# A change to a kernel

A Trainium2 kernel in raw Bass. Each change is traced through the code before it is run; then its result is given, and at the end why.

## The inputs

From the reference program:

~~~python
kernel_name = 'mk_seq_preln_d1_jaxref_r4_5c19c4'
~~~

The reference program's inputs, by name, type and shape:

~~~text
L0_attn_x: float32 [16, 512, 512]
L0_attn_Wq: float32 [256, 512]
L0_attn_Wk: float32 [256, 512]
L0_attn_Wv: float32 [512, 512]
L0_attn_Wog: float32 [512, 512]
L0_attn_Wig: float32 [8, 512]
L0_attn_big: float32 [8]
L0_attn_Wfg: float32 [8, 512]
L0_attn_bfg: float32 [8]
L0_attn_gamma: float32 [8, 64]
L0_attn_Wout: float32 [512, 512]
L0_ffn_w1: float32 [2048, 512]
L0_ffn_b1: float32 [2048]
L0_ffn_w2: float32 [512, 2048]
L0_ffn_b2: float32 [512]
~~~

## The kernel

This version passes the check below. Parts that the changes do not touch are left out, as marked.

~~~python
from contextlib import ExitStack
import concourse.bass as bass
from concourse import mybir
F32 = mybir.dt.float32
F16 = mybir.dt.float16
I32 = mybir.dt.int32
ALU = mybir.AluOpType
ACT = mybir.ActivationFunctionType
AX = mybir.AxisListType
P = 128
# ... lines 11 to 17 stand in the diff
TINY = 2.0 ** -100
HI, LO = 0, 1
def at(b, per, k):
    return b * per + k
class Chain:
    def __init__(self, b, per):
        self.b, self.per, self.n = b, per, 0
    def next(self):
        self.n += 1
        assert self.n <= self.per, self.n
        return at(self.b, self.per, self.n)
DVE_L, DVE_A = 3, 6 + 2 + 4 * 5 + 4 + 2
POOL_A = 4
def block_program(nc, x, Wq, Wk, Wv, Wog, Wig, big, Wfg, bfg, gamma, Wout, w1, b1, w2, b2, out):
    B, S, D = x.shape
    QK, DV_ALL = Wq.shape[0], Wv.shape[0]
    NH, DHV = gamma.shape
    DQ = QK // NH
    FF = w1.shape[0]
    T = S // P
    KD = D // P
    NF = FF // P
    HG = NH * DQ // P
    H4 = NH // HG
    VA = DHV + 1
    GATE_F = 32
    GROWS = GATE_F + NH
    ROW_C, ROW_EM, ROW_G = range(3)
    STACK = 2 * 32 + NH
    UNITS = FF * D // (P * D)
    LATE = S - P
    G_V, G_QK, G_O, G_OUT = range(4)
    C_V, C_QK, C_O, C_OUT = (g * D for g in range(4))
    W_GATE, W_V, W_QK, W_O, W_OUT, W_GELU, GAMMA = range(7)
    EARLY, LATER = slice(W_GATE, W_QK), slice(W_QK, GAMMA)
    assert (T, KD, HG, QK, DV_ALL) == (4, 4, 2, 256, D)
    U_GATE, U_V, U_K, U_Q, U_O, U_S = 0, 1, 2, 4, 6, 10
    U_Y = U_S + NH // 2
    X_PAIRS = (U_Y, U_Y)
    PA_USES = U_Y + T
    PS_USES = (1 + HG, 2 + HG)
    F_V, F_KEYS, F_SCORES = range(3)
    PS_FILLS = F_SCORES + HG
    U_F1, U_F2 = 0, NF
    U_T2 = -KD
    PF_USES = NF + T
    U_V2, U_GT, U_U = 0, 2, 3
    U_H = U_U + T - 1
    PH_USES = U_H + T
    gate_r = nc.dram_tensor("gate_r", (B, NH, S), F32, kind="Internal").ap()
    gate_w = nc.dram_tensor("gate_w", (B, NH, LATE), F32, kind="Internal").ap()
    with ExitStack() as ctx:
        def sb(name, shape, dt=F32):
            return ctx.enter_context(nc.sbuf_tensor(name, shape, dt))
        def pb(name):
            return ctx.enter_context(nc.psum_tensor(name, [P, 2, 512], F32))
        def sem(name):
            return ctx.enter_context(nc.semaphore(name))
        wT = sb("wT", [P, 2, KD, 4 * D], F16)
        wgT = sb("wgT", [P, KD, 2, P // 2], F16)
        w1T = sb("w1T", [P, KD, FF], F16)
        w2T = sb("w2T", [P, NF, D], F16)
        b1c = sb("b1c", [P, NF])
        b2r = sb("b2r", [P, D])
# ... lines 82 to 88 stand in the diff
        bound = sb("bound", [P, 7])
        floor2 = sb("floor2", [P, 6])
        wscale = sb("wscale", [P, 6])
        winv = sb("winv", [P, 6])
        gcol = sb("gcol", [P, KD])
        split_scale = sb("split_scale", [P, 2])
        evac = sb("evac", [P, 6])
        asum1, asum2 = sb("asum1", [P, UNITS // 2]), sb("asum2", [P, KD])
        w12 = sb("w12", [P, 4, 2])
        xin = sb("xin", [P, T, D])
        xres = sb("xres", [P, T, D])
        x1b = sb("x1b", [P, T, D])
        xT = sb("xT", [P, 2, T, KD, P], F16)
        hoT = sb("hoT", [P, T, 2, KD, P], F16)
        x2T = sb("x2T", [P, 2, T, KD, P], F16)
        qT = sb("qT", [P, HG, S])
        kT = sb("kT", [P, HG, S])
        qw = sb("qw", [P, HG, LATE])
        fcol = sb("fcol", [P, HG, T - 1])
        vaug = sb("vaug", [P, T, NH, VA])
        sig = sb("sig", [P, T, D])
        dec = sb("dec", [P, NH, S])
        ktok = sb("ktok", [P, T - 1, QK])
        cst = sb("cst", [P, T - 1, HG, VA])
        g32 = sb("g32", [P, 2, S])
        gT = sb("gT", [P, 2, NF, S], F16)
        stack = sb("stack", [STACK, S])
        gtok = sb("gtok", [P, T, 3, NH])
        stats = sb("stats", [P, T, 6])
        mean, dif, dev, ve, rstd = (sb(n, [P, T]) for n in ("mean", "dif", "dev", "ve", "rstd"))
        den, hsum, hvar, hinv = (sb(n, [P, NH]) for n in ("den", "hsum", "hvar", "hinv"))
        asums, thr, nthr = (w12[:, i, :] for i in (0, 2, 3))
        scratch = cst[:, :, :, :].rearrange("p c g n -> p (c g n)")
        ones, peaks, peak_col = scratch[:, 0:P], scratch[:, P:P + 7], scratch[:, P + 8:P + 9]
        PEAK_COLS = (EARLY, slice(LATER.start, LATER.stop + 1))
        gu, gl = g32[0:NH, 0, :], g32[0:NH, 1, :]
# ... lines 125 to 135 left out
        psh = ctx.enter_context(nc.psum_tensor("psh", [P, H4, 512], F32))
# ... lines 137 to 144 left out
        s_pchain = sem("s_pchain")
# ... lines 146 to 172 left out
        r_loaded = [sem(f"r_loaded{g}") for g in range(HG)]
# ... lines 174 to 176 left out
        pa_free = [sem("pa_free0"), sem("pa_free1")]
        pf_free = [sem("pf_free0"), sem("pf_free1")]
        ps_free = [sem("ps_free0"), sem("ps_free1")]
# ... lines 180 to 191 left out
        masked = sem("masked")
# ... lines 193 to 214 left out
        def pa_done(b, use):
            return pa_taken(b, use) + 1
        def x_index(b, k):
            return k if b == 0 else KD + X_PAIRS[k // 2] + k
        def ps_done(b, n):
            return at(b, PS_USES[n % 2], PS_USES[n % 2] - HG + n // H4 + 1)
        def in_ps(n):
            return n % H4 < 2
        def score_use(n):
            return U_S + 2 * (n // H4) + n % 2
        def score_bank(n):
            return ps[:, n % 2, :] if in_ps(n) else pa[:, score_use(n) % 2, :]
# ... lines 227 to 243 left out
        def per_head(ap, n):
            return ap.rearrange("p (a h) -> p a h", h=H4).unsqueeze(3).to_broadcast([P, HG, H4, n])
        by_bank = psh[:, :, 0:HG * VA].rearrange("p h (a v) -> p a h v", v=VA)
        heads, norms = by_bank[:, :, :, 0:DHV], by_bank[:, :, :, DHV]
        def by_head(ap):
            return ap.rearrange("p (a h v) -> p a h v", a=HG, h=H4)
# ... lines 250 to 261 left out
        def early_w2(n):
            return (dec[:, 0:T, :], dec[:, T:2 * T, :], xres[:, :, :],
# ... lines 264 to 275 left out
        def _(sp):
            sp.dma_start(xin[:, :, :], x[0].rearrange("(t p) d -> p t d", p=P)).then_inc(x_loaded, 16)
            for g, parts in enumerate(((Wv,), (Wq, Wk), (Wog,), (Wout,))):
# ... lines 279 to 283 left out
                if g == G_V:
# ... lines 285 to 287 left out
                    sp.dma_start(gate_bias[0:NH, :], big.unsqueeze(1)).then_inc(s_bias, 16)
                    sp.dma_start(gate_bias[GATE_F:GROWS, :], bfg.unsqueeze(1)).then_inc(s_bias, 16)
# ... lines 290 to 298 left out
            def residual(b, tiles):
                if isinstance(b, int) and b == 0:
                    sp.wait_ge(ps_fill, PS_FILLS)
                    sp.wait_ge(pa_fill, pa_filled(b, score_use(NH - 1)))
# ... lines 303 to 306 left out
            def gate_rows(b):
# ... lines 308 to 314 left out
                for g in range(HG):
                    sp.dma_start(dec[:, g * H4:(g + 1) * H4, :],
                                 gate_r[b, g * H4:(g + 1) * H4, :].rearrange("h s -> (h s)").partition_broadcast(P)
                                 .rearrange("p (h s) -> p h s", s=S)).then_inc(r_loaded[g], 16)
                sp.wait_ge(w_stored, at(b, 16, 16))
                for h in range(H4):
                    for g in range(HG):
                        sp.dma_start(qw[h * DQ:(h + 1) * DQ, g, :],
                                     gate_w[b, g * H4 + h, :].partition_broadcast(DQ)).then_inc(w_loaded, 16)
# ... lines 324 to 344 left out
            def heads_out(b, fb, transposed=None, load=None):
                for j in range(T):
# ... lines 347 to 352 left out
                    if j == T - 1:
                        residual(b, RES_TILES[2])
                    elif fb is not None:
                        store(fb, j, wait=False)
                    sp.dma_start(hoT[:, j, :, :, :].rearrange("p a k c -> p (a k) c"),
                                 head_parts[j % 2].rearrange("p a d -> p (a d)"),
                                 transpose=True).then_inc(hoT_loaded[j], 16)
                if fb is not None:
                    store(fb, T - 1)
            sp.wait_ge(pa_fill, x_index(0, KD - 1) + 1)
            load_x(1)
            gate_rows(0)
            for n in range(4):
                sp.wait_ge(s_tern, 4 * (n + 1))
                sp.dma_start(rows[:, 4 * n:4 * n + 4, :],
                             w2.rearrange("(n p) (c d) -> p n c d", p=P, d=D)[:, n, :, :]).then_inc(s_w12[1][n], 16)
            residual(0, RES_TILES[0])
            residual(0, RES_TILES[1])
            heads_out(0, None, lambda: sp.wait_ge(pa_fill, x_index(1, KD - 1) + 1), lambda: load_x(2))
            for b in range(1, B - 1):
                gate_rows(b)
                transpose_x2(b - 1)
                transpose_x(b + 1)
                heads_out(b, b - 1)
            gate_rows(B - 1)
            transpose_x2(B - 2)
            residual(B - 1, RES_TILES[1])
            heads_out(B - 1, B - 2)
            for t in range(T):
                store(B - 1, t)
            for t in range(T):
                sp.wait_ge(out_stored[t], 16 * B)
        @block.gpsimd
        def _(pool):
            nc.gpsimd.memset(gate_bias[:, :], 0.0)
            nc.gpsimd.memset(peak[:, :], 0.0)
# ... lines 389 to 395 stand in the diff
            nc.gpsimd.memset(half[:, :], -0.5)
# ... lines 397 to 405 stand in the diff
                pool.wait_ge(var1, at(b, 1, 1))
                nc.gpsimd.tensor_tensor(rstd[:, :], ve[:, :], half[:, 0:T], ALU.pow).then_inc(rstd1_ok, 1)
            def ternary_low():
                for u in range(0, UNITS, 2):
                    if u == 0:
                        pool.wait_ge(s_thr, 1)
# ... lines 412 to 425 stand in the diff
                pool.wait_ge(pa_free[U_Q % 2], pa_done(b, U_Q))
                nc.gpsimd.tensor_tensor(qw[:, :, :], qw[:, :, :], qT[:, :, P:S], ALU.mult).then_inc(qw_ok, 1)
            def head_norm(b, j):
                pool.wait_ge(hvar_ok, at(b, T, j + 1))
                nc.gpsimd.tensor_tensor(hinv[:, :], hvar[:, :], half[:, :], ALU.pow).then_inc(pool_a, 1)
                pool.wait_ge(pool_a, at(b, POOL_A, j + 1))
                hc = by_head(cent[j % 2])
                nc.gpsimd.tensor_tensor(hc, hc, per_head(hinv[:, :], DHV), ALU.mult).then_inc(hn_ok, 1)
            def gated_lo(b, j):
                pool.wait_ge(ho_hi, at(b, T, j + 1))
                nc.gpsimd.tensor_tensor(head_parts[j % 2][:, LO, :], cent[j % 2], head_parts[j % 2][:, HI, :],
                                        ALU.subtract).then_inc(ho_lo[j], 1)
            def residual_bias(b, t):
                use = U_Y + t
                pool.wait_ge(pa_free[use % 2], pa_done(b, use))
                if not (isinstance(b, int) and b == 0):
                    pool.wait_ge(out_stored[t], at(b, 16, 0))
                nc.gpsimd.tensor_tensor(x1b[:, t, :], xres[:, t, :], b2r[:, :], ALU.add).then_inc(x1b_ok, 1)
            def layer_norm2(b):
                pool.wait_ge(var2, at(b, 1, 1))
                nc.gpsimd.tensor_tensor(rstd[:, :], ve[:, :], half[:, 0:T], ALU.pow).then_inc(rstd2_ok, 1)
            layer_norm(0)
            def bounds(cols, step):
                n = cols.stop - cols.start
                pool.wait_ge(s_bound, step)
                nc.gpsimd.tensor_tensor(floor2[:, cols], bound[:, cols], half[:, 0:n], ALU.pow).then_inc(s_rbound, 1)
            bounds(EARLY, 1)
            bounds(LATER, 2)
            def sequence(b, ahead):
# ... lines 455 to 461 stand in the diff
                head_norm(b, 0)
                for j in range(1, T):
                    gated_lo(b, j - 1)
                    head_norm(b, j)
                gated_lo(b, T - 1)
                for t in range(T):
                    if t == 1 and b + 2 < B:
                        layer_norm(b + 2)
                    residual_bias(b, t)
                layer_norm2(b)
            sequence(0, True)
            for b in range(1, B - 1):
                sequence(b, True)
            sequence(B - 1, False)
        @block.scalar
        def _(act):
            def sum_squares(g):
                if g == G_V:
                    act.wait_ge(s_const, 1)
                elif g is None:
                    act.wait_ge(s_sums, 1)
                else:
                    act.wait_ge(s_sums, 2)
                if g is None:
                    act.wait_ge(s_wload[4], 32)
                    nc.scalar.activation(sig[0:GROWS, 0, :], th, ACT.Square,
                                         accum_out=peak[0:GROWS, W_GATE:W_GATE + 1]).then_inc(s_sums, 1)
                else:
                    act.wait_ge(s_wload[g], 32 if g == G_QK else 16)
                    nc.scalar.activation(sig[:, :, :], group_rows(g), ACT.Square,
                                         accum_out=peak[:, W_V + g:W_V + g + 1]).then_inc(s_sums, 1)
            def weights_hi(*uses):
                for n in uses:
                    g, k = weight_use(n)
                    act.wait_ge(s_wfill, n + 1)
                    if n in (USES_V[0], USES_QK[0]):
                        act.wait_ge(s_scales, 1 if n == USES_V[0] else 2)
                    if g is None:
                        nc.scalar.activation(wgT[:, :, HI, 0:GROWS], wbank[w_bank(n)][:, 0:KD * GROWS].rearrange("p (k r) -> p k r", r=GROWS),
# ... lines 501 to 560 left out
            def gates(b, fb):
# ... lines 562 to 570 left out
                act.wait_ge(pa_free[U_GATE % 2], pa_done(b, U_GATE))
# ... lines 572 to 595 left out
            def value(b, t):
                if t == 0:
                    act.wait_ge(pa_fill, pa_filled(b, U_V))
                    bank, free = pa[:, U_V % 2, :], pa_free[U_V % 2]
                elif t == 1:
                    act.wait_ge(ps_fill, at(b, PS_FILLS, F_V + 1))
                    bank, free = ps[:, 1, :], ps_free[1]
                else:
                    act.wait_ge(ph_fill, at(b, PH_USES, U_V2 + t - 1))
                    bank, free = ph[:, t - 2, :], ph_free
                nc.scalar.activation(vaug[:, t, :, 0:DHV], bank.rearrange("p (h v) -> p h v", v=DHV),
                                     ACT.Copy, scale=evac[:, W_V:W_V + 1]).then_inc(free, 1)
            def output_gate(b, *ns):
                for n in ns:
                    use = U_O + n
                    act.wait_ge(pa_fill, pa_filled(b, use))
                    nc.scalar.activation(sig[:, n, :], pa[:, use % 2, :], ACT.Copy,
                                         scale=evac[:, W_O:W_O + 1]).then_inc(pa_free[use % 2], 1)
            def sigmoids(b):
                for n in (U_O + 2, U_O + 3):
                    act.wait_ge(pa_free[n % 2], pa_done(b, n))
                nc.scalar.activation(sig[:, :, :], sig[:, :, :], ACT.Sigmoid).then_inc(sig_ok, 1)
            def gate_columns(b):
                act.wait_ge(ph_fill, at(b, PH_USES, U_GT + 1))
                nc.scalar.activation(gtok[:, :, :, :], ph[:, 0, :].rearrange("p (t a h) -> p t a h", t=T, h=32)[:, :, 0:3, 0:NH],
                                     ACT.Copy).then_inc(ph_free, 1)
            def keys(b, *ns):
                for n in ns:
                    use = U_K + n
                    act.wait_ge(pa_fill, pa_filled(b, use))
                    nc.scalar.activation(kT[:, n, :], pa[:, use % 2, :], ACT.Copy,
                                         scale=evac[:, W_QK:W_QK + 1]).then_inc(pa_free[use % 2], 1)
            def queries(b, *ns):
                if 0 in ns:
                    act.wait_ge(r_stored, at(b, 16, 16))
                    act.wait_ge(w_stored, at(b, 16, 16))
                for n in ns:
                    use = U_Q + n
                    act.wait_ge(pa_fill, pa_filled(b, use))
# ... lines 635 to 641 stand in the diff
                    for j in range(T):
                        last = nc.scalar.activation(dec[:, h, tok(j)], dec[:, h, tok(j)], ACT.Exp,
                                                    bias=gtok[:, j, ROW_C, h:h + 1])
                    last.then_inc(d_ok, 1)
            def split2_hi(fb, ks):
                for k in ks:
                    act.wait_ge(pf_fill, pf_filled(fb, U_T2 + k))
                    nc.scalar.activation(x2T[:, HI, :, k, :], by_tile(pf[:, (U_T2 + k) % 2, :]), ACT.Copy,
                                         scale=X_SCALE).then_inc(x2t_hi, 1)
            def gelu(fb, f):
                use = U_F1 + f
                act.wait_ge(pf_fill, pf_filled(fb, use))
                if f >= 2:
                    act.wait_ge(gs_ok, at(fb, NF, f - 1))
                if f == 0:
                    act.wait_ge(gate_act, at(fb, 5, 5))
                nc.scalar.activation(g32[:, f % 2, :], pf[:, use % 2, :], ACT.Gelu, bias=b1c[:, f:f + 1],
                                     scale=1.0 / X_SCALE).then_inc(pf_free[use % 2], 1)
                act.wait_ge(pf_free[use % 2], pf_done(fb, use))
                nc.scalar.activation(gT[:, HI, f, :], g32[:, f % 2, :], ACT.Copy,
                                     scale=wscale[:, W_GELU:W_GELU + 1]).then_inc(g_hi, 1)
            def squares(b, j):
                act.wait_ge(ph_free, at(b, PH_USES, U_H + j + 1))
                nc.scalar.activation(square, cent[j % 2].rearrange("p (a s) -> p a s", a=2), ACT.Square).then_inc(sq_ok, 1)
            def gated_hi(b, j):
                act.wait_ge(gated_ok, at(b, T, j + 1))
                if j >= 2:
                    act.wait_ge(hoT_loaded[j - 2], at(b, 16, 16))
                nc.scalar.activation(head_parts[j % 2][:, HI, :], cent[j % 2], ACT.Copy).then_inc(ho_hi, 1)
            def sequence(b, fb, ahead):
                run_f = fb is not None
                if run_f and ahead:
                    tokens_hi(b + 1)
                gates(b, fb)
                if run_f:
                    keys(b, 1)
# ... lines 678 to 696 left out
                decay(b, 0)
                output_gate(b, 0)
                decay(b, 2)
                output_gate(b, 1)
                decay(b, 4)
                decay(b, 6)
# ... lines 703 to 757 left out
        def _(dve):
# ... lines 759 to 772 left out
            def bounds(cols, step):
# ... lines 774 to 782 left out
                else:
                    setup_step(nc.vector.tensor_copy(bound[:, known], peak_all[:, 0:n]))
                    gelu, wout, gmax = (bound[:, c:c + 1] for c in (W_GELU, W_OUT, GAMMA))
                    setup_step(nc.vector.tensor_scalar(gelu, gelu, float(D), None, ALU.add))
# ... lines 787 to 825 left out
            def thresholds():
                dve.wait_ge(s_abs, 4 + UNITS // 2)
                nc.vector.tensor_reduce(asums[:, 0:1], asum1[:, :], AX.X, ALU.add)
                nc.vector.tensor_reduce(asums[:, 1:2], asum2[:, :], AX.X, ALU.add).then_inc(s_asum, 1)
# ... lines 830 to 833 left out
            def ternary(*units):
                for u in units:
# ... lines 836 to 843 left out
                    nc.vector.scalar_tensor_tensor(tern(u), rows[:, u, :], thr[:, 0:1], low(u), ALU.is_ge,
                                                   ALU.subtract).then_inc(s_tern, 1)
            def ternary2(q):
# ... lines 847 to 854 left out
                nc.vector.scalar_tensor_tensor(tern(u), rows[:, u, :], thr[:, 1:2], low(u), ALU.is_ge,
                                               ALU.subtract).then_inc(s_tern2, 1)
            def mean_var(stats, order, ch):
                nc.vector.tensor_tensor(mean[:, :], stats[:, :, 1], stats[:, :, 4], ALU.add)
                nc.vector.tensor_tensor(dif[:, :], stats[:, :, 1], stats[:, :, 4], ALU.subtract)
                nc.vector.tensor_tensor(dev[:, :], stats[:, :, 2], stats[:, :, 5], ALU.add).then_inc(order, 1)
# ... lines 861 to 863 left out
                nc.vector.tensor_scalar(dev[:, :], dev[:, :], 1.0 / D, LN_EPS, ALU.mult, ALU.add).then_inc(order, 1)
                dve.wait_ge(order, ch.next())
            def norm_stats(b, *tiles):
                xstats = stats if b < 2 else ahead_stats
                for t in tiles:
# ... lines 869 to 871 left out
                    if t == T - 1:
# ... lines 873 to 876 left out
                        nc.vector.tensor_tensor(ve[:, :], dif[:, :], dev[:, :], ALU.add).then_inc(var1, 1)
# ... lines 878 to 882 left out
            def split_lo(b, ks):
                for k in ks:
                    n = x_index(b, k)
                    dve.wait_ge(x_hi, b * KD + k + 1)
                    nc.vector.scalar_tensor_tensor(xT[:, LO, :, k, :], by_tile(pa[:, n % 2, :]), X_SCALE, xT[:, HI, :, k, :],
                                                   ALU.mult, ALU.subtract).then_inc(pa_free[n % 2], 1)
# ... lines 889 to 896 left out
            def gate_decay(b, ch, between):
                dve.wait_ge(gate_lo, at(b, 1, 1))
                nc.vector.tensor_tensor(th, pa[0:GROWS, U_GATE % 2, :], th, ALU.add).then_inc(pa_free[U_GATE % 2], 1)
# ... lines 900 to 907 left out
                nc.vector.tensor_scalar(gu, ge, 1.0, None, ALU.add).then_inc(gate_dve, 1)
# ... lines 909 to 911 left out
                nc.vector.tensor_tensor(gf, gf, ge, ALU.add).then_inc(dve_a, 1)
# ... lines 913 to 916 left out
                nc.vector.tensor_tensor_scan(gu, gf, gi, 0.0, ALU.add, ALU.max).then_inc(gate_dve, 1)
                for j in range(T):
                    last = nc.vector.tensor_tensor_scan(gl[:, tok(j)], one[0:NH, :].to_broadcast([NH, P]), gf[:, tok(j)], 0.0,
                                                        ALU.mult, ALU.add)
# ... lines 921 to 927 left out
                nc.vector.tensor_tensor(ge[:, 0:LATE].rearrange("h (c s) -> h c s", s=P),
                                        th[0:NH, P:S].rearrange("h (c s) -> h c s", s=P),
                                        gu[:, P - 1:LATE:P].unsqueeze(2).to_broadcast(list(chunks)), ALU.add)
                nc.vector.tensor_tensor(gf[:, 0:LATE].rearrange("h (c s) -> h c s", s=P),
                                        stack[0:NH, 0:LATE].rearrange("h (c s) -> h c s", s=P),
                                        th[0:NH, P - 1:LATE:P].unsqueeze(2).to_broadcast(list(chunks)),
                                        ALU.add).then_inc(gate_dve, 1)
                between[1]()
            def split_parts(b, ch, use, whole, halves):
                for n in range(HG):
                    dve.wait_ge(pa_free[(use + n) % 2], pa_done(b, use + n))
# ... lines 939 to 942 left out
            def weigh_keys(b, chunks, src, free):
                n = len(chunks)
                nc.vector.tensor_tensor(ktok[:, chunks[0]:chunks[0] + n, :].rearrange("p c (h d) -> p c h d", d=DQ),
                                        src.rearrange("p (c h d) -> p c h d", c=n, d=DQ),
                                        gtok[:, chunks[0]:chunks[0] + n, ROW_G, :].unsqueeze(3).to_broadcast([P, n, NH, DQ]),
                                        ALU.mult).then_inc(free, 1)
            def keys_first(b):
                dve.wait_ge(ph_free, at(b, PH_USES, U_GT + 1))
                dve.wait_ge(ps_fill, at(b, PS_FILLS, F_KEYS + 1))
                weigh_keys(b, (0, 1), ps[:, 0, :], ps_free[0])
            def keys_last(b):
                dve.wait_ge(ps_fill, at(b, PS_FILLS, F_KEYS + 1))
                weigh_keys(b, (2,), ps[:, 1, 0:QK], ps_free[1])
# ... lines 956 to 958 left out
            def state(b, j):
# ... lines 960 to 966 left out
                for g in range(HG):
                    last = nc.vector.scalar_tensor_tensor(cst[:, j, g, :], cst[:, j - 1, g, :], fcol[:, g, j - 1:j],
                                                          ph[:, g, 0:VA], ALU.mult, ALU.add)
                last.then_inc(ph_free, 1)
            def weigh(b, n):
                if in_ps(n):
                    dve.wait_ge(ps_fill, at(b, PS_FILLS, F_SCORES + n // H4 + 1))
                else:
                    dve.wait_ge(pa_fill, pa_filled(b, score_use(n)))
                dve.wait_ge(d_ok, at(b, NH, n + 1))
                nc.vector.scalar_tensor_tensor(dec[:, n, :], score_bank(n), split_scale[:, 1:2], dec[:, n, :],
                                               ALU.mult, ALU.mult).then_inc((ps_free if in_ps(n) else pa_free)[n % 2], 1)
            def head_stats(b, j, ch):
# ... lines 980 to 984 left out
                den_of = den[:, :].rearrange("p (a h) -> p a h", h=H4)
                nc.vector.tensor_tensor(den_of, norms, gtok[:, j, ROW_EM, :].rearrange("p (a h) -> p a h", h=H4), ALU.max)
                nc.vector.tensor_reduce(hsum[:, :].rearrange("p (a h) -> p a h", h=H4), heads, AX.X,
                                        ALU.add).then_inc(dve_a, 1)
# ... lines 989 to 992 left out
                nc.vector.tensor_scalar(den[:, :], den[:, :], MLSTM_EPS, None, ALU.add).then_inc(dve_a, 1)
# ... lines 994 to 1001 left out
                nc.vector.tensor_reduce(hsum[:, :], square.rearrange("p a (h v) -> p (a h) v", v=DHV), AX.X,
                                        ALU.add).then_inc(dve_a, 1)
# ... lines 1004 to 1006 left out
                nc.vector.scalar_tensor_tensor(hvar[:, :], hsum[:, :], 1.0 / DHV, den[:, :], ALU.mult,
                                               ALU.add).then_inc(hvar_ok, 1)
# ... lines 1009 to 1015 left out
            def residual(b, t, ch):
# ... lines 1017 to 1022 left out
                nc.vector.scalar_tensor_tensor(xres[:, t, :], pa[:, use % 2, :], evac[:, W_OUT:W_OUT + 1], xres[:, t, :],
                                               ALU.mult, ALU.add).then_inc(pa_free[use % 2], 1)
                dve.wait_ge(pa_free[use % 2], pa_done(b, use))
                nc.vector.bn_stats(stats[:, t, :], xres[:, t, :]).then_inc(dve_a, 1)
                dve.wait_ge(dve_a, ch.next())
                if t == T - 1:
                    mean_var(stats, dve_a, ch)
                    nc.vector.tensor_tensor(ve[:, :], dif[:, :], dev[:, :], ALU.add).then_inc(var2, 1)
# ... lines 1031 to 1048 left out
            def result(fb, t):
# ... lines 1050 to 1052 left out
                nc.vector.scalar_tensor_tensor(x1b[:, t, :], pf[:, use % 2, :], winv[:, W_GELU:W_GELU + 1], x1b[:, t, :],
                                               ALU.mult, ALU.add).then_inc(pf_free[use % 2], 1)
            def sequence(b, fb, ahead):
# ... lines 1056 to 1076 left out
                def hidden(*fs):
                    if run_f:
                        for f in fs:
                            gelu_lo(fb, f, b if ahead else None)
                if run_f:
                    if ahead:
# ... lines 1083 to 1169 left out
        def _(pe):
            PARTS = ((HI, HI), (HI, LO), (LO, HI))
            def weights(*uses):
                for n in uses:
# ... lines 1174 to 1179 left out
                    elif k == 0:
# ... lines 1181 to 1223 left out
            def take_pa(b, use):
                count = pa_taken(b, use)
                if not (isinstance(count, int) and count == 0):
                    pe.wait_ge(pa_free[use % 2], count)
# ... lines 1228 to 1234 left out
            def transposes(b, ks):
                for k in ks:
                    n = x_index(b, k)
                    bank = pa[:, n % 2, :]
                    if n >= 2:
                        pe.wait_ge(pa_free[n % 2], n // 2)
# ... lines 1241 to 1245 left out
            def x_ready(b):
                if isinstance(b, int) and b <= 1:
                    for n in (x_index(b, KD - 2), x_index(b, KD - 1)):
                        pe.wait_ge(pa_free[n % 2], n // 2 + 1)
                else:
                    pe.wait_ge(xT_loaded, at(b, 16, -16))
# ... lines 1252 to 1267 left out
            def late_values(b, t):
                if not (isinstance(b, int) and b == 0):
                    pe.wait_ge(ph_free, at(b, PH_USES, 0))
                if t == 1:
                    if not (isinstance(b, int) and b == 0):
                        pe.wait_ge(ps_free[1], at(b, PS_USES[1], 0))
                    bank, fill = ps[:, 1, :], ps_fill
                else:
                    bank, fill = ph[:, t - 2, :], ph_fill
                token_products(bank, xT[:, :, t, :, :], C_V).then_inc(fill, 1)
# ... lines 1278 to 1294 left out
            def key_tokens_all(b):
                for n in range(HG):
                    pe.wait_ge(pa_free[(U_K + n) % 2], pa_done(b, U_K + n))
                if not (isinstance(b, int) and b == 0):
                    pe.wait_ge(ps_free[0], at(b, PS_USES[0], 0))
                    pe.wait_ge(ph_free, at(b, PH_USES, 0))
                pe.wait_ge(ps_free[1], at(b, PS_USES[1], 1))
                key_tokens(0, ps[:, 0, 0:QK])
                key_tokens(1, ps[:, 0, QK:2 * QK])
                key_tokens(2, ps[:, 1, 0:QK]).then_inc(ps_fill, 1)
            def outer(b, j):
                take_ph(b, U_U + j)
                if j == 2:
                    pe.wait_ge(ps_free[1], at(b, PS_USES[1], 2))
                if j == 0:
                    pe.wait_ge(ps_free[0], at(b, PS_USES[0], 1))
                    pe.wait_ge(pa_free[U_V % 2], pa_done(b, U_V))
                    pe.wait_ge(ps_free[1], at(b, PS_USES[1], 1))
                    pe.wait_ge(ph_free, at(b, PH_USES, U_V2 + 2))
                for g in range(HG):
                    for h in range(H4):
                        own = slice(h * DQ, (h + 1) * DQ)
                        last = nc.tensor.matmul(ph[own, g, 0:VA], ktok[:, j, g * P + h * DQ:g * P + (h + 1) * DQ],
                                                vaug[:, j, g * H4 + h, :], start=True, stop=True)
                last.then_inc(ph_fill, 1)
            def scores(b, g):
                heads_of = range(g * H4, (g + 1) * H4)
                for n in heads_of:
                    if not in_ps(n):
                        take_pa(b, score_use(n))
                    else:
                        pe.wait_ge(ps_free[n % 2], ps_done(b, n) - 1)
                if g == 0:
                    pe.wait_ge(kq_split, at(b, 2, 2))
                for j in range(T):
                    for i, (ks, qs) in enumerate(PARTS):
                        for h, n in enumerate(heads_of):
                            rows_of = slice(h * DQ, (h + 1) * DQ)
                            last = nc.tensor.matmul(score_bank(n)[:, tok(j)], k_halves[rows_of, ks, g, tok(j)],
                                                    q_halves[rows_of, qs, g, tok(j)], start=(i == 0), stop=(i == 2))
                            if j == T - 1 and i == 2 and h > 0:
                                last.then_inc(ps_fill if in_ps(n) else pa_fill, 1)
# ... lines 1337 to 1346 stand in the diff
                    for g in range(HG):
                        for h in range(H4):
                            own = slice(h * DQ, (h + 1) * DQ)
                            nc.tensor.matmul(psh[:, h, g * VA:(g + 1) * VA], qw[own, g, tok(j - 1)], cst[own, j - 1, g, :],
                                             start=(g == 0), stop=False, skip_group_check=True)
            def chunk_head(b, j, h):
                g, i = divmod(h, H4)
                last = nc.tensor.matmul(psh[:, i, g * VA:(g + 1) * VA], dec[:, h, tok(j)], vaug[:, j, h, :],
                                        start=(j == 0 and g == 0), stop=(g == HG - 1), skip_group_check=True)
                if h == NH - 1:
                    last.then_inc(ph_fill, 1)
            def project(b, t):
                pe.wait_ge(hoT_loaded[t], at(b, 16, 16))
                tokens(b, U_Y + t, hoT[:, t, :, :, :], C_OUT)
            def transposes2(fb, ks):
                for k in ks:
                    bank = take_pf(fb, U_T2 + k)
                    for t in range(T):
                        if k == 0:
                            pe.wait_ge(xn2_ok, at(fb, T, t + 1))
                        last = nc.tensor.transpose(bank[:, tok(t)], xres[:, t, tok(k)], ident[:, :])
                    last.then_inc(pf_fill, 1)
            def up(fb, f):
                bank = take_pf(fb, U_F1 + f)
                for k in range(KD):
                    if f == 0 and isinstance(fb, int) and fb == B - 1:
                        pe.wait_ge(pf_free[(U_T2 + k) % 2], pf_done(fb, U_T2 + k))
                    elif f == 0 and k == 0:
                        pe.wait_ge(x2T_loaded, at(fb, 16, 16))
                    for part in (HI, LO):
                        last = nc.tensor.matmul(bank, w1T[:, k, tok(f)], x2T[:, part, :, k, :],
                                                start=(k == 0 and part == HI), stop=(k == KD - 1 and part == LO))
                last.then_inc(pf_fill, 1)
            def down(fb, t, fs, b=None, j=None):
                bank = take_pf(fb, U_F2 + t) if fs[0] == 0 else pf[:, (U_F2 + t) % 2, :]
                if j is not None:
                    chunk_state(b, j)
                for f in fs:
                    if t == 0 and (f % 4 == 0 or f >= NF - 4):
                        pe.wait_ge(gs_ok, at(fb, NF, max(f + 1, min(f + 4, NF - 4))))
                    for part in (HI, LO):
                        last = nc.tensor.matmul(bank, gT[:, part, f, tok(t)], w2T[:, f, :],
                                                start=(f == 0 and part == HI), stop=(f == NF - 1 and part == LO),
                                                skip_group_check=True)
                        if f == NF - 1 and part == LO:
                            last.then_inc(pf_fill, 1)
                        if j is not None:
                            chunk_head(b, j, 2 * (f - fs[0]) + part)
            QUARTERS = [range(NF // 4 * i, NF // 4 * (i + 1)) for i in range(4)]
            def sequence(b, fb, ahead):
                def hidden(*fs):
                    if fb is not None:
                        for f in fs:
                            up(fb, f)
                def model(t, *quarters):
                    if fb is not None:
                        for q in quarters:
                            down(fb, t, QUARTERS[q])
                def chunk(j, t, q):
                    if fb is not None:
                        down(fb, t, QUARTERS[q], b, j)
                    else:
                        chunk_state(b, j)
                        for h in range(NH):
                            chunk_head(b, j, h)
                first = fb is None
                def prepare(*uses):
                    if first:
                        weights(*uses)
                if first:
                    weights_ready(USE_GATE)
                gates(b)
                prepare(*USES_QK[0:2])
                if first:
                    weights_ready(*USES_V)
# ... lines 1422 to 1428 stand in the diff
                    if first and t == 0:
                        maxima(3, 1, 2)
                    if t in (0, T - 1):
                        prepare(USES_QK[2 if t == 0 else 3])
                prepare(*USES_O[0:2])
                if first:
                    weights_ready(*USES_QK)
                for n in range(HG):
                    features(b, U_K + n, C_QK + QK + n * P)
                    prepare(USES_O[n + 2])
                gate_columns(b)
                for n in range(HG):
                    features(b, U_Q + n, C_QK + n * P)
                if first:
                    weights_ready(*USES_O)
                key_tokens_all(b)
                for n in range(T):
                    tokens(b, U_O + n, xT[:, :, n, :, :], C_O)
                    if first and n == 1:
                        weight_sums()
                outer(b, 0)
                hidden(0, 1)
                for n in range(NH):
                    if n % H4 == 0:
                        scores(b, n // H4)
                    if first:
                        ternary_transpose(n)
                    hidden(2 + n)
                def between(q):
                    if first:
                        ternary2_transpose(q)
                def transpose_next(*ks):
                    if first:
                        weights_ready(*(USES_OUT[k] for k in ks))
                        transposes(b + 1, ks)
                def weights_out(*ks):
                    if first:
                        used = (score_use(NH - 2), score_use(NH - 1))
                        for k, n in zip(ks, used if ks[0] == 0 else (x_index(b + 1, 0), x_index(b + 1, 1))):
                            pe.wait_ge(pa_free[k % 2], pa_done(b, n) if ks[0] == 0 else n // 2 + 1)
                        weights(*(USES_OUT[k] for k in ks))
                outer(b, 1)
                hidden(10, 11, 12)
                outer(b, 2)
                hidden(13, 14, 15)
                model(0, 0)
                chunk(0, 0, 1)
                weights_out(0, 1)
                between(0)
                model(0, 2, 3)
                chunk(1, 1, 0)
                between(1)
                transpose_next(0, 1)
                model(1, 1, 2)
                chunk(2, 1, 3)
                weights_out(2, 3)
                between(2)
                model(2, 0, 1)
                chunk(3, 2, 2)
                transpose_next(2, 3)
                model(2, 3)
                between(3)
                if first:
# ... lines 1492 to 1506 stand in the diff
            maxima(2, 0, 1)
            transposes(0, (2, 3))
            weights(USE_GATE)
            x_ready(0)
            sequence(0, None, True)
            for b in range(1, B - 1):
                sequence(b, b - 1, True)
            sequence(B - 1, B - 2, False)
            transposes2(B - 1, range(KD))
            for f in range(NF):
                up(B - 1, f)
            for t in range(T):
                down(B - 1, t, range(NF))
_INS = ["x", "Wq", "Wk", "Wv", "Wog", "Wig", "big", "Wfg", "bfg", "gamma", "Wout"]
_FFN = ["w1", "b1", "w2", "b2"]
def kernel(**inputs):
    import numpy as np
    import concourse.bacc as bacc
    from concourse.bass_utils import run_bass_kernel_spmd
    nc = bacc.Bacc("TRN2", target_bir_lowering=False, num_devices=1)
    arrays, args = {}, []
    for name in [f"L0_attn_{n}" for n in _INS] + [f"L0_ffn_{n}" for n in _FFN]:
        a = np.ascontiguousarray(inputs[name])
        arrays[name] = a
        args.append(nc.dram_tensor(name, a.shape, mybir.dt.from_np(a.dtype), kind="ExternalInput").ap())
    shape = inputs["L0_attn_x"].shape
    out = nc.dram_tensor("out", shape, F32, kind="ExternalOutput").ap()
    block_program(nc, *args, out)
    return run_bass_kernel_spmd(nc, [arrays], core_ids=[0]).results[0]["out"]
~~~

## The check

Each version is built for the chip and then run in the instruction-level simulator with its race detector on. The run must end, and the outputs must be finite and agree with the reference within bounds. A version can fail by a data race, a semaphore race, a deadlock, NaN or inf, wrong values, a read of memory that it has not written, or a refusal by the build. The simulator fills memory that was never written with NaN and refuses most reads of bytes that still belong to an earlier tile.

## Change 1, to the kernel above

~~~diff
--- before.py
+++ after.py
@@ -11,7 +11,6 @@
 CAP = 15.0
 MLSTM_EPS = 1e-6
 LN_EPS = 1e-5
-MASKED = -30000.0
 X_SCALE = 2.0 ** 11
 H_SCALE = 2.0 ** 12
 TOP = 2.0 ** 15
@@ -82,7 +81,6 @@
         gate_bias = sb("gate_bias", [GROWS, 1])
         ident = sb("ident", [P, P])
         ident16 = sb("ident16", [P, P], F16)
-        causal = sb("causal", [P, P])
         one = sb("one", [P, 1])
         half = sb("half", [P, NH])
         peak = sb("peak", [P, 7])
@@ -389,7 +387,6 @@
             nc.gpsimd.memset(th, 0.0).then_inc(s_const, 1)
             nc.gpsimd.memset(wgT[:, :, :, :], 0.0)
             nc.gpsimd.memset(ident[:, :], 0.0)
-            nc.gpsimd.memset(causal[:, :], 0.0)
             nc.gpsimd.memset(one[:, :], 1.0)
             nc.gpsimd.memset(stack[:, :], 0.0)
             nc.gpsimd.memset(ones, 1.0)
@@ -397,9 +394,7 @@
             nc.gpsimd.memset(vaug[:, :, :, DHV:VA], 1.0).then_inc(s_pchain, 1)
             pool.wait_ge(s_pchain, 1)
             nc.gpsimd.affine_select(out=ident[:, :], in_=ident[:, :], compare_op=ALU.not_equal, fill=1.0,
-                                    base=0, pattern=[[-1, P]], channel_multiplier=1)
-            nc.gpsimd.affine_select(out=causal[:, :], in_=causal[:, :], compare_op=ALU.is_ge, fill=MASKED,
-                                    base=0, pattern=[[1, P]], channel_multiplier=-1).then_inc(s_pchain, 1)
+                                    base=0, pattern=[[-1, P]], channel_multiplier=1).then_inc(s_pchain, 1)
             pool.wait_ge(s_pchain, 2)
             nc.gpsimd.tensor_copy(ident16[:, :], ident[:, :]).then_inc(s_ident, 1)
             def layer_norm(b):
@@ -412,14 +407,15 @@
                     if u >= 4:
                         pool.wait_ge(s_tern, u - 3)
                     nc.gpsimd.tensor_scalar(low(u), rows[:, u, :], nthr[:, 0:1], None, ALU.is_le).then_inc(s_low[0], 1)
-            def decay(b):
-                for n in range(NH // 2):
-                    if n % 2 == 0:
-                        pool.wait_ge(r_loaded[n // 2], at(b, 16, 16))
-                    rows_of = dec[:, 2 * n:2 * n + 2, :].rearrange("p h (t s) -> p (h t) s", s=P)
-                    nc.gpsimd.tensor_tensor(rows_of, rows_of,
-                                            causal[:, :].unsqueeze(1).to_broadcast([P, 2 * T, P]),
-                                            ALU.add).then_inc(masked, 1)
+            def earlier_only(b, n):
+                for h in (2 * n, 2 * n + 1):
+                    if in_ps(h):
+                        pool.wait_ge(ps_free[h % 2], ps_done(b, h))
+                    else:
+                        pool.wait_ge(pa_free[h % 2], pa_done(b, score_use(h)))
+                rows_of = dec[:, 2 * n:2 * n + 2, :].rearrange("p h (t s) -> p (h t) s", s=P)
+                nc.gpsimd.affine_select(out=rows_of, in_=rows_of, compare_op=ALU.is_ge, fill=0.0, base=0,
+                                        pattern=[[0, 2 * T], [1, P]], channel_multiplier=-1).then_inc(masked, 1)
             def weigh_queries(b):
                 pool.wait_ge(fcol_ok, at(b, 1, 1))
                 pool.wait_ge(pa_free[(U_Q + 1) % 2], pa_done(b, U_Q + 1))
@@ -455,7 +451,6 @@
                 first = isinstance(b, int) and b == 0
                 if first:
                     layer_norm(b + 1)
-                decay(b)
                 if first:
                     ternary_low()
                 weigh_queries(b)
@@ -635,7 +630,8 @@
                     nc.scalar.activation(qT[:, n, :], pa[:, use % 2, :], ACT.Copy,
                                          scale=evac[:, W_GELU:W_GELU + 1]).then_inc(pa_free[use % 2], 1)
             def decay(b, first):
-                act.wait_ge(masked, at(b, NH // 2, first // 2 + 1))
+                if first % H4 == 0:
+                    act.wait_ge(r_loaded[first // H4], at(b, 16, 16))
                 if first == 0:
                     act.wait_ge(ph_free, at(b, PH_USES, U_GT + 1))
                 for h in (first, first + 1):
@@ -1337,10 +1333,7 @@
             def chunk_state(b, j):
                 take_ph(b, U_H + j)
                 if j == 0:
-                    for n in range(2):
-                        pe.wait_ge(ps_free[n], at(b, PS_USES[n], PS_USES[n]))
-                    for n in (NH - 2, NH - 1):
-                        pe.wait_ge(pa_free[n % 2], pa_done(b, score_use(n)))
+                    pe.wait_ge(masked, at(b, NH // 2, NH // 2))
                 if j == 1:
                     pe.wait_ge(qw_ok, at(b, 1, 1))
                 if j > 0:
@@ -1422,7 +1415,7 @@
                 for t in range(T):
                     if t == 0:
                         tokens(b, U_V, xT[:, :, t, :, :], C_V)
-                    else:
+                    elif b != 1:
                         if first and t == 2:
                             pe.wait_ge(s_bound, 2)
                         late_values(b, t)
@@ -1492,15 +1485,22 @@
                     weights_ready(*USES_OUT)
                 project(b, 0)
                 model(3, 0, 1)
+                if first:
+                    x_ready(1)
+                    late_values(1, 1)
                 between(4)
                 project(b, 1)
                 model(3, 2, 3)
+                if first:
+                    late_values(1, 2)
                 between(5)
+                if first:
+                    late_values(1, 3)
                 project(b, 2)
                 between(6)
                 between(7)
                 project(b, 3)
-                if ahead:
+                if ahead and not first:
                     x_ready(b + 1)
             weights(*USES_V)
             transposes(0, (0, 1))
~~~

### Trace

1. Hunks, in order.
 - Constants: `MASKED` removed.
 - SBUF: `causal` ([P, P] F32) removed.
 - Pool setup: the `causal` memset and its `affine_select` are removed; the increment of `s_pchain` moves to the `ident` select.
 - Pool: helper `decay(b)` (waits `r_loaded`, adds the mask to `dec`, increments `masked`) becomes `earlier_only(b, n)` (waits `ps_free`/`pa_free`, selects on `dec`, increments `masked`).
 - Pool `sequence`: the line `decay(b)` is removed.
 - Activation `decay(b, first)`: the wait on `masked` becomes a wait on `r_loaded[first // H4]`.
 - PE `chunk_state`, j == 0: four waits on `ps_free`/`pa_free` become one wait, `masked` at `at(b, NH // 2, NH // 2)`.
 - PE `sequence`, values: `else` becomes `elif b != 1`.
 - PE `sequence`, tail: `x_ready(1)` and `late_values(1, 1..3)` move into block 0; the closing `x_ready(b + 1)` is skipped when first.

2. Sizes. The assert gives T = 4, KD = 4, HG = 2, QK = 256. HG = NH * DQ // P and NH * DQ = QK hold for any NH. `gated_lo` and `chunk_head(b, j, 2 * (f - fs[0]) + part)` over a quarter of NF cover all heads. `hidden(2 + n)` for n in range(NH) followed by `hidden(10, 11, 12)` gives NH = 8. So H4 = 4, NH // 2 = 4, U_Y = 14, and PH_USES = 6 + 4 = 10.

3. Pool setup chain. `s_pchain` reaches 1 with the `vaug` memset, the `ident` select waits for 1 and now raises it to 2, and `wait_ge(s_pchain, 2)` precedes the copy into `ident16`. The increment previously rode on the second select, and the copy needs only the first. Is the copy ordered behind the write of `ident`? Yes: the increment sits on the instruction that writes it. This closes.

4. Do readers of `causal` or `MASKED` remain? The printed reader was Pool `decay`, and it is gone. No other printed line names either. This closes as far as the print goes.

5. Activation `decay(b, first)`. It is called with first = 0, 2, 4, 6. At first = 0 it waits for `r_loaded[0]` to reach 16 in block 0, and at first = 4 for `r_loaded[1]` to reach 16. Each semaphore gets one DMA of 16 per block, filling `dec[:, g * 4:(g + 1) * 4, :]`. The full count of 16 is what the Trainium skill requires before DMA data counts as landed. Heads 2 and 3 follow the first wait, heads 6 and 7 the second. The operand `gtok` is covered by `ph_free` at first == 0. The Exp now writes in place on unmasked rows. Could it overflow in the entries that the mask covered before? That depends on forget-gate values not shown. The new select would replace finite values in those entries, provided that it runs.

6. DVE `weigh(b, n)` waits `d_ok`, multiplies scores into `dec[:, n, :]` and increments `ps_free` or `pa_free`. `earlier_only` would wait for exactly those counts for heads 2n and 2n+1. In block 0, heads 0 and 1 are in ps: `ps_done(0, 0)` = 3 - 2 + 0 + 1 = 2 and `ps_done(0, 1)` = 4 - 2 + 0 + 1 = 3. Heads 2 and 3 use pa, with `score_use(2)` = 10 and `score_use(3)` = 11. The waits name the right products. The pattern `[[0, 2T], [1, P]]` with channel multiplier -1 keeps column minus partition >= 0, the same triangle as before. The body of the helper is sound.

7. Who calls `earlier_only`? The name is new, so no line of the earlier program can have called it; a call has to be an added line. The added lines hold its `def` and nothing else of that name. Could the Pool `sequence` hunk have it? After the hunk it reads `first = ...`, `if first: layer_norm(b + 1)`, `if first: ternary_low()`, `weigh_queries(b)`, then the printed `head_norm(b, 0)`. The hunk headers agree: -412,14 +407,15 turns an offset of 5 into 4, -455,7 +451,6 makes it 5, and the next is -635,7 +630,8. No added line is missing between them. The helper is defined and never traced.

8. Who then raises `masked`? Formerly the only printed increment was in Pool `decay(b)`, four per block, and the removed wait `at(b, NH // 2, first // 2 + 1)` counted 1 to 4 in block 0 and 5 to 8 in block 1. That scheme fits exactly four increments per block. A further hidden incrementer would have let the Exp start before the mask was applied in the passing version. So `masked` had one producer, now gone. It stays at 0.

9. The waiter. PE in block 0, with fb None: after `outer(0, 1)` and `outer(0, 2)`, `chunk(0, 0, 1)` calls `chunk_state(0, 0)`. It runs `take_ph(0, U_H)` and then `pe.wait_ge(masked, at(0, 4, 4))`, a wait for 4 while the value is 0. The call is unconditional in block 0. Does PE reach it? Its earlier work needs the scores, values and weights, whose waits on `pa_free`, `ps_free`, `ph_free` and `kq_split` do not depend on `masked`. The Exp no longer depends on `masked` either. PE therefore arrives and stops; a block further upstream would be a hang as well.

10. What follows from PE stopping. `chunk_head(0, 0, 7)` never increments `ph_fill` for U_H. The DVE head statistics of block 0 get no bank, `hvar_ok` is never raised, and Pool stands at `head_norm(0, 0)`. `heads_out(0, None, ...)` on SP needs the gated head output, so the final `out_stored` counts are never met. No engine has a way around this.

11. Do the missing writes cause a race earlier? Pool now touches `dec` in no traced instruction after setup, so there is no Pool access left to race with DVE or Activation there. The four waits dropped from `chunk_state` guarded PE's reads of `dec`, but PE makes none of them before the stop. Wrong triangle values would arise only if PE read `dec`.

12. Remaining hunks. `late_values(1, t)` in block 0 waits `ph_free` >= `at(1, 10, 0)` = 10 and, for t = 1, `ps_free[1]` >= `at(1, 4, 0)` = 4. Chunk 3 of block 0 comes earlier on PE, so its DVE releases can meet the first; `ps_free[1]` uses of block 0 are value 1, keys 2, and heads 1 and 5, which is 4. The bank `ps[:, 1, :]` is therefore free. `x_ready(1)` waits on counts of transposes issued before by `transpose_next(2, 3)`. In block 1 the three calls are skipped by `elif b != 1`, so each `ps_fill`/`ph_fill` increment still happens once and in order before block 1's later uses. No cycle shows here, and all of it lies after the stop in step 9.

13. Weighing. The move of the value products and the new wait in Activation hold up. The helper that should apply the causal select and count `masked` is never called, while PE waits for four of its increments in block 0. This is certain on every schedule and is met before any output is stored. A possible overflow in the unmasked Exp is data dependent; it stands behind the hang in likelihood, since nothing shown makes it certain. The forecast is that the run does not end: PE stands at `pe.wait_ge(masked, ...)` for ever.

Verdict before the run: it deadlocks (chance of passing: 2 in 100).

### Result

The version deadlocked.

~~~text
DeadlockException: Deadlock detected!
simulate(): machine quiescent with 61 timeline(s) still parked — deadlock:
  core 0 I-104: parked on SemWait { wait: SyncWait { sync_type: semaphore, id: 210, ant_name: Some("ho_lo0"), wait_mode: sem_ge_imm, wait_value: Some(1), wait_reg: None }, receive_overhead_ns: 0 }
  core 0 I-1718: parked on SemWait { wait: SyncWait { sync_type: semaphore, id: 179, ant_name: Some("ph_free"), wait_mode: sem_ge_imm, wait_value: Some(7), wait_reg: None }, receive_overhead_ns: 8 }
  core 0 I-4919: parked on SemWait { wait: SyncWait { sync_type: semaphore, id: 172, ant_name: Some("ph_fill"), wait_mode: sem_ge_imm, wait_value: Some(7), wait_reg: None }, receive_overhead_ns: 7 }
[cut]
~~~

## Trying a fix

Steps 7 to 9 found it: `earlier_only` has no call, so `masked` stays 0 and PE cannot pass `chunk_state(0, 0)`. The cut message shows consequences: `ph_fill` and `ph_free` waits for 7, one past the six uses before `U_H`, and `ho_lo0` for 1.

~~~diff
--- before.py
+++ after.py
@@ -455,4 +455,6 @@
                     ternary_low()
                 weigh_queries(b)
+                for n in range(NH // 2):
+                    earlier_only(b, n)
                 head_norm(b, 0)
                 for j in range(1, T):
~~~

Four calls per block supply the counts that PE awaits, each after the two weighed heads. `weigh_queries` needs only queries and `fcol`, and `state` uses `fcol` before chunk 0, so that order adds no cycle. The select precedes `head_norm`, which needs chunk 0. Remaining risks are `ternary_low` now standing before chunk 0, a large unmasked Exp, and the early `late_values(1, t)`, whose partners on DVE and Activation are partly left out. Chance of passing: 84 in 100.

The patched version passed the check.

The run confirms that the four calls per block satisfy the `masked` wait and end the hang; the patched version was not run on a chip. The patch cures the fault, because the causal select now runs too, and it gives up no part of the change. The forecast's order of `fcol` before chunk 0 rests partly on the left-out `take_ph` and on left-out lines of DVE, and the early `late_values` had no run of their own.

## Why change 1 failed

The deciding rule comes from the code: a wait whose count no instruction supplies never ends. The Trainium skill's page on debugging hangs lists unsatisfiable semaphore waits as a cause of hangs, so a chip would hang too (not run). Before the change, Pool `sequence` called `decay(b)` inline in every block, and `chunk_state` waited on `ps_free` and `pa_free`, which the weighing on DVE raises.

The trace in hindsight. The forecast was right, and steps 7 to 9 decided it. One slip stands in step 2: `gated_lo` takes no head index and does not run over a quarter of NF. The value NH = 8 rests on `chunk_head` and the `hidden` calls, and it is right.

Step 8 inferred the single producer from the old counts, and step 11's claim that Pool touches `dec` nowhere else leans on the left-out definitions of `low(u)` and `rows`. The second does not matter to the stop. The first does, since another producer could have met PE's wait; the hang, and its end once the four calls were added, bear it out.

The Exp overflow doubt of step 5 and the moved `late_values` of step 12 are present in the patched version. Its pass settles both for the check's inputs, not for a chip.

To carry over. When a change replaces or moves what raises a semaphore, or moves a wait on it, find the call that issues the increments and count them against each wait before checking the body of the producer.
